# A change to a kernel

A Trainium2 kernel in raw Bass. Each change is traced through the code before it is run; then its result is given, and at the end why.

## The inputs

From the reference program:

~~~python
kernel_name = 'mk_conv_attn_hybrid_d2_conv_nchw512_r2_37b21f'
~~~

The reference program's inputs, by name, type and shape:

~~~text
x: float32 [16, 256, 32, 32]
L0_conv_Wq: float32 [32, 256]
L0_conv_bq: float32 [32]
L0_conv_Wk: float32 [32, 256]
L0_conv_bk: float32 [32]
L0_conv_Wv: float32 [32, 256]
L0_conv_bv: float32 [32]
L0_conv_Wo: float32 [256, 32]
L0_conv_bo: float32 [256]
L0_conv_gamma: float32 [1]
L1_attn_K1_w: float32 [256, 256]
L1_attn_K1_b: float32 [256]
L1_attn_Q1_w: float32 [256, 256]
L1_attn_K2_w: float32 [256, 256]
L1_attn_K2_b: float32 [256]
L1_attn_Q2_w: float32 [256, 256]
L1_attn_V_w: float32 [256, 256]
L1_attn_lambda_q1: float32 [8, 1]
L1_attn_lambda_k1: float32 [8, 1]
L1_attn_lambda_q2: float32 [8, 1]
L1_attn_lambda_k2: float32 [8, 1]
L1_attn_gn_w: float32 [256]
L1_attn_gn_b: float32 [256]
L1_attn_out_w: float32 [256, 256]
L1_attn_out_b: float32 [256]
L1_ffn_router: float32 [256, 8]
L1_ffn_shared_gate: float32 [256, 128]
L1_ffn_shared_up: float32 [256, 128]
L1_ffn_shared_down: float32 [128, 256]
L1_ffn_W_gate: float32 [8, 256, 128]
L1_ffn_W_up: float32 [8, 256, 128]
L1_ffn_W_down: float32 [8, 128, 256]
~~~

## The kernel

This version passes the check below.

~~~python
from contextlib import ExitStack
import numpy as np
import concourse.bass as bass
from concourse import mybir
F32 = mybir.dt.float32
F32R = mybir.dt.float32r
ACT = mybir.ActivationFunctionType
ALU = mybir.AluOpType
AX = mybir.AxisListType
P = 128
B, C, N = 16, 256, 1024
CT = C // P
NT = N // P
HALF = 512
NH = N // HALF
CR = 32
NR = N // P
HEADS, HD = 8, 32
UNITS = 2 * HEADS
SCALE = float(HD) ** -0.5
E, HID = 8, 128
NE = E + 1
CQ = 256
AUX = 96
KS = AUX + 2
NST, NP, NS = 4, 4, 2
PAIRS = NT // 2
SUMMED = UNITS * PAIRS - 1
LN_EPS = 1e-5
W_QK = 0
W_V = W_QK + 4 * CT * C
W_O = W_V + CT * C
W_R = W_O + CT * C
W_GU = W_R + CT * E
W_SEL = W_GU + NE * 2 * CT * HID
W_SPLIT = W_SEL + E
F_QKV = 0
F_DOWN = F_QKV + CT * 3 * CR
F_WO = F_DOWN + NE * C
F_ID = F_WO + C
F_BLK = F_ID + P
F_IDX = F_BLK + P
F_VEC = F_IDX + NT * E
(V_BVK, V_BO, V_GAM, V_K1B, V_K2B, V_GNW, V_GNB, V_OUTB, V_LAM, V_BQ) = (
    0, 1, 3, 4, 6, 8, 10, 12, 14, 46)
F_ALL = F_VEC + V_BQ + CR
AHEAD = NT + 5
PROJ_UNIT = 5
def ring_order():
    before = [("proj", t) for t in range(4)] + [("score", 0, q) for q in range(NT)] + [("turn", 0)]
    before += [("score", *divmod(n, NT)) for n in range(NT, AHEAD)]
    beside = {}
    for u in range(UNITS):
        for kt in range(NT):
            beside[u, kt] = [("turn", u + 1)] if kt == 4 and u + 1 < UNITS else []
            n = u * NT + kt + AHEAD
            if n < UNITS * NT:
                beside[u, kt].append(("score", *divmod(n, NT)))
            if u == PROJ_UNIT and kt % 2:
                beside[u, kt].append(("proj", 4 + kt // 2))
    return before, beside
BEFORE, BESIDE = ring_order()
RING = BEFORE + [item for place in sorted(BESIDE) for item in BESIDE[place]]
RING_AT = {item: n for n, item in enumerate(RING)}
SLOT_USES = [len(range(s, UNITS, NST)) for s in range(NST)]
STACK_DMAS, AUX_DMAS = 5, 2
DVE_STEPS = 144
def build(nc, x, w_split, w_full, out):
    ctx = ExitStack()
    with ctx:
        def sb(name, shape, dt=F32):
            return ctx.enter_context(nc.sbuf_tensor(name, shape, dt))
        def sem(name):
            return ctx.enter_context(nc.semaphore(name))
        wh = sb("w_hi", [P, W_SPLIT], F32R)
        wl = sb("w_lo", [P, W_SEL], F32R)
        wf = sb("w_full", [P, F_ALL])
        ones = sb("ones", [P, CR])
        gbo = sb("gamma_bo", [P, CT])
        nlam = sb("minus_lambda", [P, HEADS])
        xin = sb("x_tile", [P, CT, N])
        res = sb("residual", [P, CT, N])
        xh = sb("act_hi", [P, CT, N], F32R)
        xl = sb("act_lo", [P, CT, N], F32R)
        stage = sb("stage", [P, 2, 4, N])
        stack = sb("stack", [P, NST, 2, N], F32R)
        probs = sb("probs", [P, NP, N])
        psums = sb("prob_sums", [P, NS, N])
        vt = sb("v_tokens", [P, NT, C])
        ocm = xin
        oh = sb("o_head", [P, 2, CQ])
        rec = sb("recip_sum", [P, CQ])
        comb_t = stack[:, NST - 1, 0, :]
        nm = sb("minus_max", [P, 2, NT])
        mrow = sb("max_rows", [NT, 2, 2, P], F32R)
        small = sb("small", [P, 160])
        route = sb("route", [P, 6, NT * E])
        ot = route[:, 0:4, :].rearrange("p a n -> p (a n)")
        flat = stage[:, :, :, :].rearrange("p a t n -> p (a t n)")
        xt = flat[:, 0:NT * C].rearrange("p (t c) -> p t c", t=NT)
        vk_sb = flat[0:2 * CR, 4096:4096 + N]
        qt_sb = flat[:, 5120:5120 + NR * CR].rearrange("p (r c) -> p r c", r=NR)
        kt_sb = flat[:, 5376:5376 + NR * CR].rearrange("p (r c) -> p r c", r=NR)
        a2_sb = flat[0:CR, 5632:5632 + C]
        at_sb = flat[0:CR, 5888:5888 + 5 * CR].rearrange("p (a c) -> p a c", a=5)
        on_sb = flat[:, 0:CT * N].rearrange("p (t n) -> p t n", t=CT)
        th = flat[:, 0:2 * HALF].rearrange("p (s n) -> p s n", s=2)
        hid = flat[:, 1024:1024 + 2 * HALF].rearrange("p (s n) -> p s n", s=2)
        gu = flat[:, 2048:2048 + HALF]
        guu = flat[:, 2560:2560 + HALF]
        lrow = flat[:, 3072:3072 + N]
        ps = ctx.enter_context(nc.psum_tensor("psum", [P, 8, HALF], F32))
        def wide(slot):
            return ps[:, 2 * slot:2 * slot + 2, :]
        def ident():
            return wf[:, F_ID:F_ID + P]
        def vec(c, n=1, rows=P):
            return wf[0:rows, F_VEC + c:F_VEC + c + n]
        def conv_small(c):
            return small[0:CR, 32 + c:33 + c]
        raw_in, full_in, setup = sem("raw_weights_in"), sem("full_weights_in"), sem("setup_done")
        setup_step = sem("setup_step")
        filled = sem("constants_filled")
        x_in, x_used, y_out = sem("x_in"), sem("x_used"), sem("y_out")
        step = sem("dve_step")
        q_full, q_ready, vk_full, vk_ready = sem("conv_q_filled"), sem("conv_q_ready"), sem("conv_vk_filled"), sem("conv_vk_ready")
        kt_in, a_full, a_max, a_exp = sem("conv_keys_in"), sem("conv_scores_filled"), sem("conv_max"), sem("conv_exp")
        a_rec, a_ready, a2_full, a2_ready = sem("conv_recip"), sem("conv_probs_ready"), sem("conv_wo_filled"), sem("conv_wo_ready")
        c_full = sem("conv_filled")
        t_full, t_var, t_sd, t_rs = sem("tokens_filled"), sem("ln_var"), sem("ln_sd"), sem("ln_rstd")
        n_act, n_dve = sem("ln_normed_act"), sem("ln_normed_dve")
        back_full, back_hi, back_lo = sem("back_filled"), sem("back_hi"), sem("back_lo")
        v_full, v_ready = sem("v_filled"), sem("v_ready")
        ring_full, ring_free = sem("ring_filled"), sem("ring_free")
        proj_hi = sem("proj_hi")
        stack_in = [sem(f"stack_in{s}") for s in range(NST)]
        aux_in = [sem(f"aux_in{s}") for s in range(NST)]
        st_full, p_ready, pv_done = sem("st_filled"), sem("probs_ready"), sem("pv_done")
        pair_ready, ones_done = sem("pair_ready"), sem("ones_done")
        o_free, oh_ready = sem("o_free"), sem("o_head_ready")
        o_in = [sem(f"o_in{s}") for s in range(2)]
        g_stat, g_full, g_var, g_sd, g_coef = sem("gn_stat"), sem("gn_filled"), sem("gn_var"), sem("gn_sd"), sem("gn_coefficients")
        on_ready, on_hi, on_lo = sem("on_ready"), sem("on_hi"), sem("on_lo")
        y1_full, y1_ready = sem("y1_filled"), sem("y1_ready")
        r_full, r_rows, r_z, r_exp, r_comb = sem("router_filled"), sem("router_rows"), sem("router_z"), sem("router_exp"), sem("combine_ready")
        cb_full, cb_hi, cb_lo = sem("combine_filled"), sem("combine_hi"), sem("combine_lo")
        f_full, f_th, f_hid, f_down, f_out = (
            sem("ffn_filled"), sem("ffn_tanh"), sem("ffn_hidden"), sem("ffn_down"), sem("ffn_out"))
        block = ctx.enter_context(nc.Block())
        @block.sync
        def _(sp):
            sp.dma_start(wf[:, :], w_full).then_inc(full_in, 16)
            sp.dma_start(flat[:, 0:W_SPLIT], w_split).then_inc(raw_in, 16)
            sp.dma_start(xin[:, :, :], x[0].rearrange("(t p) n -> p t n", p=P)).then_inc(x_in, 16)
            def load_keys(n):
                sp.wait_ge(vk_ready, n * NH + NH)
                sp.dma_start(kt_sb.rearrange("p r c -> p (r c)"), vk_sb[CR:2 * CR, :]
                             .rearrange("p (a n) -> p a n", a=4)).then_inc(kt_in, 16)
            load_keys(0)
            def batch(b, following):
                def load_stack(u):
                    s, rows, m = u % NST, slice(HD * (u // 2 % 4), HD * (u // 2 % 4) + HD), u % 2
                    st = stack[:, s, :, :].bitcast(F32)
                    q_parts = ((st[HD:2 * HD, 0, :], stage[rows, 1, 2 * m, :]),
                               (st[2 * HD:3 * HD, 0, :], stage[rows, 0, 2 * m, :]))
                    k_parts = ((st[0:HD, :, :], stage[rows, 0, 2 * m:2 * m + 2, :]),
                               (st[HD:2 * HD, 1, :], stage[rows, 0, 2 * m + 1, :]),
                               (st[2 * HD:3 * HD, 1, :], stage[rows, 1, 2 * m + 1, :]))
                    for t, parts in ((2 * m, q_parts), (2 * m + 1, k_parts)):
                        if u % 8 < 2:
                            last = 3 if u == 9 else t
                            sp.wait_ge(ring_free, b * len(RING) + RING_AT["proj", 4 * (u // 8) + last] + 1)
                        elif u >= NST and t == 2 * m:
                            sp.wait_ge(pv_done, b * UNITS * NT + (u - NST + 1) * NT)
                        for dst, src in parts:
                            sp.dma_start(dst, src).then_inc(stack_in[s], 16)
                def load_aux(u):
                    sp.wait_ge(ring_free, b * len(RING) + RING_AT["turn", u] + 1)
                    for part in range(2):
                        sp.dma_start(stack[AUX + part:AUX + part + 1, u % NST, 0, :].bitcast(F32)
                                     .rearrange("p (t n) -> p t n", t=NT),
                                     mrow[:, u % 2, part, :].bitcast(F32)).then_inc(aux_in[u % NST], 16)
                def save_head(h):
                    sp.wait_ge(oh_ready, b * HEADS + h + 1)
                    for c in range(4):
                        sp.dma_start(ocm[HD * (h % 4):HD * (h % 4) + HD, h // 4, c * CQ:(c + 1) * CQ],
                                     oh[HD * c:HD * c + HD, h % 2, :]).then_inc(o_in[h % 2], 16)
                for u in (0, 1, 2, 3):
                    load_stack(u)
                load_aux(0)
                for u in range(UNITS):
                    if u and u - 1 + NST < UNITS:
                        load_stack(u - 1 + NST)
                    if u + 1 < UNITS:
                        load_aux(u + 1)
                    if u % 2 == 0 and u:
                        save_head(u // 2 - 1)
                save_head(HEADS - 1)
                sp.wait_ge(on_lo, b * NH * CT + NH * CT)
                sp.dma_start(xin[:, :, :], x[following].rearrange("(t p) n -> p t n", p=P)).then_inc(x_in, 16)
                load_keys(b + 1)
                for half in range(NH):
                    sp.wait_ge(f_out, b * NH * CT + NH * CT + CT * (half + 1))
                    cols = slice(half * HALF, (half + 1) * HALF)
                    sp.dma_start(out[b].rearrange("(t p) n -> p t n", p=P)[:, :, cols],
                                 res[:, :, cols]).then_inc(y_out, 16)
            with sp.Fori(0, B - 1) as b:
                batch(b, b + 1)
            batch(B - 1, B - 1)
            sp.wait_ge(y_out, (B + 1) * NH * 16)
        @block.gpsimd
        def _(pool):
            nc.gpsimd.memset(ones[:, :], 1.0).then_inc(filled, 1)
            pool.wait_ge(filled, 1)
            nc.gpsimd.memset(stack[AUX:P, :, :, :].bitcast(F32), 1.0).then_inc(filled, 1)
            with pool.Fori(0, B) as b:
                for n in range(SUMMED):
                    pool.wait_ge(p_ready, b * 2 * UNITS * NT + 4 * (n + 1))
                    if n >= NS:
                        pool.wait_ge(ones_done, b * UNITS * PAIRS + n - NS + 1)
                    nc.gpsimd.tensor_tensor(psums[:, n % NS, :], probs[:, 2 * n % NP, :],
                                            probs[:, (2 * n + 1) % NP, :], ALU.add).then_inc(pair_ready, 1)
        @block.scalar
        def _(act):
            act.wait_ge(raw_in, 16)
            nc.scalar.activation(wh[:, :], flat[:, 0:W_SPLIT], ACT.Copy).then_inc(setup, 1)
            act.wait_ge(full_in, 16)
            act.wait_ge(setup_step, 2)
            nc.scalar.activation(small[:, 16:32], small[:, 0:16], ACT.Exp).then_inc(setup_step, 1)
            def conv_vk(n, half):
                act.wait_ge(vk_full, n * NH + half + 1)
                nc.scalar.activation(vk_sb[:, half * HALF:(half + 1) * HALF], ps[0:2 * CR, 2 + 2 * half, :],
                                     ACT.Identity, bias=vec(V_BVK, rows=2 * CR)).then_inc(vk_ready, 1)
            def conv_exp(n):
                act.wait_ge(a_max, n + 1)
                nc.scalar.activation(at_sb[:, 0, :], ps[0:CR, 7, 0:CR], ACT.Exp, bias=conv_small(0),
                                     accum_out=conv_small(1)).then_inc(a_exp, 1)
            act.wait_ge(setup, 4)
            conv_vk(0, 0)
            conv_vk(0, 1)
            conv_exp(0)
            with act.Fori(0, B) as b:
                def layer_norm(i):
                    act.wait_ge(t_var, b * 2 + i + 1)
                    nc.scalar.activation(small[:, 64:72], small[:, 56:64], ACT.Sqrt).then_inc(t_sd, 1)
                    act.wait_ge(t_rs, b * 2 + i + 1)
                    for k in range(2):
                        for tt in (2 * k, 2 * k + 1):
                            last = nc.scalar.activation(
                                xt[:, tt, :], ps[:, 4 + k, (tt % 2) * C:(tt % 2 + 1) * C], ACT.Identity,
                                bias=small[:, 80 + tt:81 + tt], scale=small[:, 72 + tt:73 + tt])
                        last.then_inc(n_act, 1)
                    if i == 1:
                        conv_vk(b + 1, 0)
                    for k in range(4):
                        act.wait_ge(back_full, b * 8 + 4 * i + k + 1)
                        cols = slice((k // 2) * HALF, (k // 2 + 1) * HALF)
                        nc.scalar.activation(xh[:, k % 2, cols], ps[:, k, :], ACT.Copy).then_inc(back_hi, 1)
                layer_norm(0)
                def project(n):
                    g, t = divmod(n, 4)
                    act.wait_ge(ring_full, b * len(RING) + RING_AT["proj", n] + 1)
                    dst = stage[:, 0, t, :].bitcast(F32R)
                    src = wide(RING_AT["proj", n] % 2).rearrange("p h n -> p (h n)")
                    if t % 2 == 0:
                        ins = nc.scalar.activation(dst, src, ACT.Copy, scale=SCALE)
                    else:
                        ins = nc.scalar.activation(dst, src, ACT.Identity,
                                                   bias=vec((V_K1B, V_K2B)[t // 2] + g))
                    ins.then_inc(proj_hi, 1)
                for t in range(4):
                    project(t)
                for k in range(4):
                    act.wait_ge(v_full, b * 4 + k + 1)
                    nc.scalar.activation(vt[:, 2 * k:2 * k + 2, :],
                                         ps[:, 4 + k, :].rearrange("p (t c) -> p t c", t=2),
                                         ACT.Copy).then_inc(v_ready, 1)
                for u in range(UNITS):
                    for kt in range(NT):
                        k = u * NT + kt
                        if k >= NP:
                            act.wait_ge(pv_done, b * UNITS * NT + k - NP + 1)
                            if k % 2 == 0:
                                act.wait_ge(pair_ready, b * SUMMED + (k - NP) // 2 + 1)
                        for half in range(2):
                            act.wait_ge(st_full, b * 2 * UNITS * NT + 2 * k + half + 1)
                            nc.scalar.activation(probs[:, k % NP, half * HALF:(half + 1) * HALF],
                                                 ps[:, 4 + half, :], ACT.Exp).then_inc(p_ready, 1)
                        for item in BESIDE[u, kt]:
                            if item[0] == "proj":
                                if item[1] == 4:
                                    for s in range(NST):
                                        done = len(range(s, 8, NST))
                                        act.wait_ge(stack_in[s], (b * SLOT_USES[s] + done) * STACK_DMAS * 16)
                                project(item[1])
                act.wait_ge(g_var, b + 1)
                nc.scalar.activation(small[:, 104:106], small[:, 102:104], ACT.Sqrt).then_inc(g_sd, 1)
                act.wait_ge(g_coef, b + 1)
                for s in range(2):
                    act.wait_ge(o_in[s], (b + 1) * (HEADS // 2) * 4 * 16)
                for half in range(NH):
                    cols = slice(half * HALF, (half + 1) * HALF)
                    for t in range(CT):
                        nc.scalar.activation(xh[:, t, cols], ocm[:, t, cols], ACT.Identity, scale=small[:, 106 + t:107 + t],
                                             bias=small[:, 108 + t:109 + t]).then_inc(on_hi, 1)
                layer_norm(1)
                act.wait_ge(r_z, b + 1)
                nc.scalar.activation(route[:, 1, :], route[:, 0, :], ACT.Exp).then_inc(r_exp, 1)
                for i in range(NH * NE):
                    if i == 1:
                        act.wait_ge(cb_full, b + 1)
                        nc.scalar.activation(comb_t[0:E, :], ps[0:E, 0:2, :].rearrange("p h n -> p (h n)"),
                                             ACT.Copy).then_inc(cb_hi, 1)
                        conv_vk(b + 1, 1)
                    if i == NE + 1:
                        conv_exp(b + 1)
                    act.wait_ge(f_full, b * NH * NE + i + 1)
                    if i >= 2:
                        act.wait_ge(f_hid, b * NH * NE + i - 1)
                    nc.scalar.activation(th[:, i % 2, :], ps[:, 2 + 3 * (i % 2), :], ACT.Tanh,
                                         scale=0.5).then_inc(f_th, 1)
        @block.vector
        def _(dve):
            v = nc.vector
            dve.wait_ge(full_in, 16)
            lam = wf[:, F_VEC + V_LAM:F_VEC + V_LAM + 32].rearrange("p (m a h) -> p m a h", m=2, a=2)
            for m in range(2):
                v.tensor_tensor(small[:, 8 * m:8 * m + 8], lam[:, m, 0, :], lam[:, m, 1, :],
                                ALU.mult).then_inc(setup_step, 1)
            v.tensor_scalar(gbo[:, :], vec(V_BO, 2), vec(V_GAM), None, ALU.mult).then_inc(setup, 1)
            dve.wait_ge(setup_step, 3)
            v.tensor_tensor(small[:, 40:48], small[:, 24:32], small[:, 16:24], ALU.subtract).then_inc(setup_step, 1)
            dve.wait_ge(setup_step, 4)
            v.tensor_scalar(nlam[:, :], small[:, 40:48], -0.2, None, ALU.add).then_inc(setup, 1)
            dve.wait_ge(setup, 3)
            v.tensor_tensor(wl[:, :], flat[:, 0:W_SEL], wh[:, 0:W_SEL], ALU.subtract).then_inc(setup, 1)
            dve.wait_ge(setup, 4)
            v.memset(small[:, 0:1], 0.0).then_inc(f_out, NH * CT)
            v.memset(small[:, 1:2], 0.0).then_inc(y_out, NH * 16)
            def conv_q(n):
                dve.wait_ge(q_full, n + 1)
                v.tensor_tensor(qt_sb, ps[:, 1, 0:NR * CR].rearrange("p (r c) -> p r c", r=NR),
                                vec(V_BQ, CR).unsqueeze(1).broadcast_to([P, NR, CR]), ALU.add).then_inc(q_ready, 1)
            def conv_max(n):
                dve.wait_ge(a_full, n + 1)
                v.tensor_reduce(conv_small(0), ps[0:CR, 7, 0:CR], AX.X, ALU.max, negate=True).then_inc(a_max, 1)
            def conv_probs(n):
                dve.wait_ge(a_exp, n + 1)
                v.reciprocal(conv_small(2), conv_small(1)).then_inc(a_rec, 1)
                dve.wait_ge(a_rec, n + 1)
                v.tensor_scalar(at_sb[:, 1:5, :], at_sb[:, 0:1, :].broadcast_to([CR, 4, CR]), conv_small(2),
                                None, ALU.mult).then_inc(a_ready, 1)
            def conv_wo(n):
                dve.wait_ge(a2_full, n + 1)
                v.tensor_scalar(a2_sb, ps[0:CR, 7, 0:C], vec(V_GAM, rows=CR), None, ALU.mult).then_inc(a2_ready, 1)
            conv_q(0)
            conv_max(0)
            conv_probs(0)
            conv_wo(0)
            with dve.Fori(0, B) as b:
                taken = [0]
                def link(ins):
                    taken[0] += 1
                    ins.then_inc(step, 1)
                    dve.wait_ge(step, b * DVE_STEPS + taken[0])
                dve.wait_ge(y_out, b * NH * 16 + NH * 16)
                for k in range(4):
                    t, cols = k % 2, slice((k // 2) * HALF, (k // 2 + 1) * HALF)
                    dve.wait_ge(c_full, b * 4 + 1 + k)
                    v.scalar_tensor_tensor(res[:, t, cols], ps[:, k, :], gbo[:, t:t + 1], xin[:, t, cols],
                                           ALU.add, ALU.add).then_inc(x_used, 1)
                def layer_norm(i):
                    for k in range(4):
                        dve.wait_ge(t_full, b * 8 + 4 * i + k + 1)
                        for tt in (2 * k, 2 * k + 1):
                            v.bn_stats(small[:, 112 + 6 * (tt % 8):118 + 6 * (tt % 8)],
                                       ps[:, 4 + k, (tt % 2) * C:(tt % 2 + 1) * C]).then_inc(step, 1)
                            taken[0] += 1
                    dve.wait_ge(step, b * DVE_STEPS + taken[0])
                    even, odd = small[:, 113:160:6], small[:, 116:160:6]
                    link(v.tensor_tensor(small[:, 40:48], even, odd, ALU.add))
                    v.tensor_tensor(small[:, 48:56], small[:, 114:160:6], small[:, 117:160:6],
                                    ALU.add).then_inc(step, 1)
                    taken[0] += 1
                    link(v.tensor_tensor(small[:, 88:96], even, odd, ALU.subtract))
                    link(v.scalar_tensor_tensor(small[:, 88:96], small[:, 88:96], 0.25, small[:, 88:96],
                                                ALU.mult, ALU.mult))
                    link(v.tensor_scalar(small[:, 48:56], small[:, 48:56], 1.0 / C, LN_EPS, ALU.mult, ALU.add))
                    v.tensor_tensor(small[:, 56:64], small[:, 48:56], small[:, 88:96], ALU.add).then_inc(t_var, 1)
                    dve.wait_ge(t_sd, b * 2 + i + 1)
                    link(v.reciprocal(small[:, 72:80], small[:, 64:72]))
                    v.scalar_tensor_tensor(small[:, 80:88], small[:, 40:48], -0.5, small[:, 72:80],
                                           ALU.mult, ALU.mult).then_inc(t_rs, 1)
                    dve.wait_ge(t_rs, b * 2 + i + 1)
                    for k in range(2, 4):
                        for tt in (2 * k, 2 * k + 1):
                            last = v.tensor_scalar(xt[:, tt, :], ps[:, 4 + k, (tt % 2) * C:(tt % 2 + 1) * C],
                                                   small[:, 72 + tt:73 + tt], small[:, 80 + tt:81 + tt],
                                                   ALU.mult, ALU.add)
                        last.then_inc(n_dve, 1)
                    if i == 1:
                        conv_q(b + 1)
                    for k in range(4):
                        cols = slice((k // 2) * HALF, (k // 2 + 1) * HALF)
                        dve.wait_ge(back_hi, b * 8 + 4 * i + k + 1)
                        v.tensor_tensor(xl[:, k % 2, cols], ps[:, k, :], xh[:, k % 2, cols],
                                        ALU.subtract).then_inc(back_lo, 1)
                layer_norm(0)
                def ring_step(item):
                    n = RING_AT[item]
                    dve.wait_ge(ring_full, b * len(RING) + n + 1)
                    flat_in = wide(n % 2).rearrange("p h n -> p (h n)")
                    if item[0] == "proj":
                        t = item[1] % 4
                        dve.wait_ge(proj_hi, b * 8 + item[1] + 1)
                        dst, hi = stage[:, 1, t, :].bitcast(F32R), stage[:, 0, t, :]
                        bias = vec((V_K1B, V_K2B)[t // 2] + item[1] // 4)
                        v.scalar_tensor_tensor(dst, flat_in, SCALE if t % 2 == 0 else bias, hi,
                                               ALU.mult if t % 2 == 0 else ALU.add,
                                               ALU.subtract).then_inc(ring_free, 1)
                    elif item[0] == "score":
                        _, u, q = item
                        v.tensor_reduce(nm[:, u % 2, q:q + 1], flat_in, AX.X, ALU.max,
                                        negate=True).then_inc(ring_free, 1)
                    else:
                        u = item[1]
                        if u >= 2:
                            s = (u - 2) % NST
                            dve.wait_ge(aux_in[s], (b * SLOT_USES[s] + (u - 2) // NST + 1) * AUX_DMAS * 16)
                        rows = ps[0:NT, 2 * (n % 2), 0:P]
                        link(v.tensor_copy(mrow[:, u % 2, 0, :], rows))
                        v.tensor_tensor(mrow[:, u % 2, 1, :], rows, mrow[:, u % 2, 0, :],
                                        ALU.subtract).then_inc(ring_free, 1)
                def sum_recips(u, part):
                    dve.wait_ge(ones_done, b * UNITS * PAIRS + (u + 1) * PAIRS)
                    if u and part == 0:
                        dve.wait_ge(o_free, b * UNITS + u)
                    cols = slice(part * CQ // 2, (part + 1) * CQ // 2)
                    taken[0] += 1
                    v.reciprocal(rec[:, cols], ps[:, 6 + u % 2, CQ + cols.start:CQ + cols.stop]).then_inc(step, 1)
                def head_out(u):
                    h, bank = u // 2, 6 + u % 2
                    dve.wait_ge(step, b * DVE_STEPS + taken[0])
                    if u % 2 == 0:
                        if h >= 2:
                            dve.wait_ge(o_in[h % 2], (b * (HEADS // 2) + h // 2) * 4 * 16)
                        v.tensor_tensor(oh[:, h % 2, :], ps[:, bank, 0:CQ], rec[:, :], ALU.mult).then_inc(o_free, 1)
                    else:
                        v.scalar_tensor_tensor(ot[:, :], ps[:, bank, 0:CQ], nlam[:, h:h + 1], rec[:, :],
                                               ALU.mult, ALU.mult).then_inc(o_free, 1)
                        dve.wait_ge(o_free, b * UNITS + u + 1)
                        v.tensor_tensor(oh[:, h % 2, :], oh[:, h % 2, :], ot[:, :], ALU.add).then_inc(oh_ready, 1)
                        dve.wait_ge(oh_ready, b * HEADS + h + 1)
                        v.bn_stats(small[:, 112 + 6 * h:118 + 6 * h], oh[:, h % 2, :]).then_inc(step, 1)
                        taken[0] += 1
                for item in BEFORE:
                    ring_step(item)
                for u in range(UNITS + 1):
                    for kt in range(NT):
                        for item in BESIDE.get((u, kt), []):
                            ring_step(item)
                        if u and kt in (2, 3):
                            sum_recips(u - 1, kt - 2)
                        if u and kt == 5:
                            head_out(u - 1)
                dve.wait_ge(step, b * DVE_STEPS + taken[0])
                means = small[:, 113:160:3]
                v.tensor_copy(small[:, 0:16], means).then_inc(step, 1)
                taken[0] += 1
                link(v.tensor_tensor(small[:, 40:56], means, means, ALU.mult))
                link(v.scalar_tensor_tensor(small[:, 16:32], small[:, 114:160:3], 2.0 / CQ, small[:, 40:56],
                                            ALU.mult, ALU.add))
                v.tensor_reduce(small[:, 88:96], small[:, 0:32].rearrange("p (a n) -> p a n", n=4), AX.X,
                                ALU.add).then_inc(g_stat, 1)
                dve.wait_ge(g_full, b + 1)
                groups = ps[:, 0, 0:8].rearrange("p (a s) -> p a s", s=2)
                for side in range(2):
                    rows = slice(64 * side, 64 * side + 64)
                    v.tensor_copy(small[rows, 96:100], groups[rows, :, side]).then_inc(step, 1)
                    taken[0] += 1
                dve.wait_ge(step, b * DVE_STEPS + taken[0])
                link(v.tensor_tensor(small[:, 100:102], small[:, 96:98], small[:, 96:98], ALU.mult))
                link(v.tensor_tensor(small[:, 100:102], small[:, 98:100], small[:, 100:102], ALU.subtract))
                v.tensor_scalar(small[:, 102:104], small[:, 100:102], LN_EPS, None, ALU.add).then_inc(g_var, 1)
                dve.wait_ge(g_sd, b + 1)
                link(v.reciprocal(small[:, 106:108], small[:, 104:106]))
                link(v.tensor_tensor(small[:, 106:108], small[:, 106:108], vec(V_GNW, 2), ALU.mult))
                link(v.tensor_tensor(small[:, 108:110], small[:, 96:98], small[:, 106:108], ALU.mult))
                v.tensor_tensor(small[:, 108:110], vec(V_GNB, 2), small[:, 108:110], ALU.subtract).then_inc(g_coef, 1)
                dve.wait_ge(g_coef, b + 1)
                for s in range(2):
                    dve.wait_ge(o_in[s], (b + 1) * (HEADS // 2) * 4 * 16)
                for half in range(NH):
                    cols = slice(half * HALF, (half + 1) * HALF)
                    for t in range(CT):
                        v.tensor_scalar(on_sb[:, t, cols], ocm[:, t, cols], small[:, 106 + t:107 + t],
                                        small[:, 108 + t:109 + t], ALU.mult, ALU.add).then_inc(on_ready, 1)
                    for t in range(CT):
                        dve.wait_ge(on_ready, b * NH * CT + half * CT + t + 1)
                        dve.wait_ge(on_hi, b * NH * CT + half * CT + t + 1)
                        v.tensor_tensor(xl[:, t, cols], on_sb[:, t, cols], xh[:, t, cols],
                                        ALU.subtract).then_inc(on_lo, 1)
                for k in range(4):
                    t, cols = k % 2, slice((k // 2) * HALF, (k // 2 + 1) * HALF)
                    dve.wait_ge(y1_full, b * 4 + k + 1)
                    v.scalar_tensor_tensor(res[:, t, cols], ps[:, k, :], vec(V_OUTB + t), res[:, t, cols],
                                           ALU.add, ALU.add).then_inc(y1_ready, 1)
                layer_norm(1)
                def r3(i):
                    return route[:, i, :].rearrange("p (t e) -> p t e", t=NT)
                def wide8(col):
                    return small[:, col:col + NT].unsqueeze(2).broadcast_to([P, NT, E])
                dve.wait_ge(r_full, b * 2 + 1)
                v.tensor_copy(lrow, ps[:, 0:2, :].rearrange("p h n -> p (h n)")).then_inc(r_rows, 1)
                dve.wait_ge(r_full, b * 2 + 2)
                lg = ps[:, 0, 0:NT * E].rearrange("p (t e) -> p t e", t=NT)
                link(v.tensor_reduce(small[:, 0:8], lg, AX.X, ALU.max, negate=True))
                v.tensor_tensor(r3(0), lg, wide8(0), ALU.add).then_inc(r_z, 1)
                dve.wait_ge(r_exp, b + 1)
                link(v.tensor_reduce(small[:, 0:8], r3(1), AX.X, ALU.add))
                link(v.reciprocal(small[:, 8:16], small[:, 0:8]))
                link(v.tensor_tensor(r3(0), r3(1), wide8(8), ALU.mult))
                idx = wf[:, F_IDX:F_IDX + NT * E].rearrange("p (t e) -> p t e", t=NT)
                source = 0
                for rank in range(2):
                    link(v.tensor_reduce(small[:, 0:8], r3(source), AX.X, ALU.max))
                    link(v.tensor_tensor(r3(1), r3(source), wide8(0), ALU.is_equal))
                    link(v.tensor_tensor(r3(1), r3(1), idx, ALU.mult))
                    link(v.tensor_reduce(small[:, 8:16], r3(1), AX.X, ALU.max))
                    link(v.tensor_tensor(r3(2 + rank), r3(1), wide8(8), ALU.is_equal))
                    if rank == 0:
                        link(v.scalar_tensor_tensor(r3(4), r3(2), -2.0, r3(0), ALU.mult, ALU.add))
                        source = 4
                link(v.tensor_tensor(r3(2), r3(2), r3(3), ALU.add))
                v.tensor_tensor(r3(5), r3(2), r3(0), ALU.mult).then_inc(r_comb, 1)
                for i in range(NH * NE):
                    half, e = divmod(i, NE)
                    if i == 1:
                        dve.wait_ge(cb_hi, b + 1)
                        v.tensor_tensor(comb_t[32:32 + E, :], ps[0:E, 0:2, :].rearrange("p h n -> p (h n)"),
                                        comb_t[0:E, :], ALU.subtract).then_inc(cb_lo, 1)
                    if i == NE + 1:
                        conv_max(b + 1)
                        conv_probs(b + 1)
                    if i == NE + 2:
                        conv_wo(b + 1)
                    bank = 2 + 3 * (i % 2)
                    dve.wait_ge(f_th, b * NH * NE + i + 1)
                    if i:
                        dve.wait_ge(f_hid, b * NH * NE + i)
                    link(v.scalar_tensor_tensor(gu, th[:, i % 2, :], 1.0, ps[:, bank, :], ALU.add, ALU.mult))
                    if i >= 2:
                        dve.wait_ge(f_down, b * NH * NE + i - 1)
                    if e == 0:
                        v.scalar_tensor_tensor(hid[:, i % 2, :], gu, 0.5, ps[:, bank + 1, :],
                                               ALU.mult, ALU.mult).then_inc(f_hid, 1)
                    else:
                        link(v.tensor_tensor(guu, gu, ps[:, bank + 1, :], ALU.mult))
                        v.tensor_tensor(hid[:, i % 2, :], guu, ps[:, bank + 2, :], ALU.mult).then_inc(f_hid, 1)
                    if e == NE - 1:
                        dve.wait_ge(f_down, b * NH * NE + i + 1)
                        for t in range(CT):
                            cols = slice(half * HALF, (half + 1) * HALF)
                            v.tensor_tensor(res[:, t, cols], ps[:, t, :], res[:, t, cols],
                                            ALU.add).then_inc(f_out, 1)
                assert taken[0] == DVE_STEPS, taken[0]
        @block.tensor
        def _(pe):
            mm = nc.tensor.matmul
            def split_mm(dst, w, wn, act_cols, first=True, last=True):
                n, ins = 0, None
                for kt in range(CT):
                    for wt, xx in ((wh, xh), (wl, xh), (wh, xl)):
                        ins = mm(dst, wt[:, w + kt * wn[0]:w + kt * wn[0] + wn[1]], xx[:, kt, act_cols],
                                 start=(first and n == 0), stop=(last and n == 3 * CT - 1))
                        n += 1
                return ins
            pe.wait_ge(full_in, 16)
            pe.wait_ge(setup, 4)
            pe.wait_ge(filled, 2)
            wqvk = wf[:, F_QKV:F_QKV + CT * 3 * CR].rearrange("p (t w) -> p t w", t=CT)
            def conv_q(n):
                pe.wait_ge(x_in, n * 16 + 16)
                xq = xin[:, :, :].rearrange("p t (m r) -> p t r m", r=NR)
                for r in range(NR):
                    for kt in range(CT):
                        last = mm(ps[:, 1, r * CR:(r + 1) * CR], xq[:, kt, r, :], wqvk[:, kt, 0:CR],
                                  start=(kt == 0), stop=(kt == CT - 1))
                last.then_inc(q_full, 1)
            def conv_vk(half):
                for kt in range(CT):
                    last = mm(ps[0:2 * CR, 2 + 2 * half, :], wqvk[:, kt, CR:3 * CR],
                              xin[:, kt, half * HALF:(half + 1) * HALF], start=(kt == 0), stop=(kt == CT - 1))
                last.then_inc(vk_full, 1)
            def conv_scores(n):
                pe.wait_ge(q_ready, n + 1)
                pe.wait_ge(kt_in, n * 16 + 16)
                for r in range(NR):
                    last = mm(ps[0:CR, 7, 0:CR], qt_sb[:, r, :], kt_sb[:, r, :], start=(r == 0), stop=(r == NR - 1))
                last.then_inc(a_full, 1)
            def conv_wo(n):
                pe.wait_ge(a_ready, n + 1)
                mm(ps[:, 7, 0:C], at_sb[:, 1:5, :].rearrange("p a c -> p (a c)"), wf[0:CR, F_WO:F_WO + C],
                   start=True, stop=True).then_inc(a2_full, 1)
            conv_q(0)
            for half in range(NH):
                conv_vk(half)
            conv_scores(0)
            conv_wo(0)
            with pe.Fori(0, B) as b:
                pe.wait_ge(f_out, b * NH * CT + NH * CT)
                pe.wait_ge(a2_ready, b + 1)
                for k in range(4):
                    mm(ps[:, k, :], a2_sb[:, (k % 2) * P:(k % 2 + 1) * P],
                       vk_sb[0:CR, (k // 2) * HALF:(k // 2 + 1) * HALF], start=True, stop=True).then_inc(c_full, 1)
                def layer_norm(i):
                    for tt in range(NT):
                        if tt % 4 == 0:
                            pe.wait_ge((x_used, y1_ready)[i], b * 4 + tt // 2 + 2)
                        for ct in range(CT):
                            last = nc.tensor.transpose(ps[:, 4 + tt // 2, (tt % 2) * C + ct * P:(tt % 2) * C + ct * P + P],
                                                       res[:, ct, tt * P:(tt + 1) * P], ident())
                        if tt % 2:
                            last.then_inc(t_full, 1)
                    if i == 1:
                        conv_q(b + 1)
                        conv_vk(0)
                    pe.wait_ge(n_act, b * 4 + 2 * i + 2)
                    pe.wait_ge(n_dve, b * 4 + 2 * i + 2)
                    for k in range(4):
                        if i and k == 1:
                            pe.wait_ge(q_ready, b + 2)
                        if i and k == 2:
                            pe.wait_ge(vk_ready, b * NH + NH + 1)
                        for q in range(4):
                            tt = 4 * (k // 2) + q
                            last = nc.tensor.transpose(ps[:, k, q * P:(q + 1) * P],
                                                       xt[:, tt, (k % 2) * P:(k % 2 + 1) * P], ident())
                        last.then_inc(back_full, 1)
                layer_norm(0)
                def ring_step(item):
                    n = RING_AT[item]
                    if n >= 2:
                        pe.wait_ge(ring_free, b * len(RING) + n - 1)
                    slot = wide(n % 2)
                    if item[0] == "proj":
                        g, t = divmod(item[1], 4)
                        for half in range(NH):
                            if item[1] == 0:
                                pe.wait_ge(back_lo, b * 8 + 2 * half + 2)
                            last = split_mm(slot[:, half, :], W_QK + t * CT * C + g * P, (C, P),
                                            slice(half * HALF, (half + 1) * HALF))
                    elif item[0] == "score":
                        _, u, q = item
                        s = u % NST
                        if q == 0:
                            pe.wait_ge(stack_in[s], (b * SLOT_USES[s] + u // NST + 1) * STACK_DMAS * 16)
                        for half in range(NH):
                            last = mm(slot[:, half, :], stack[0:AUX, s, 0, q * P:(q + 1) * P],
                                      stack[0:AUX, s, 1, half * HALF:(half + 1) * HALF], start=True, stop=True)
                    else:
                        u = item[1]
                        pe.wait_ge(ring_free, b * len(RING) + RING_AT["score", u, NT - 1] + 1)
                        last = nc.tensor.transpose(slot[0:NT, 0, 0:P], nm[:, u % 2, :], ident())
                    last.then_inc(ring_full, 1)
                def weighted(u, kt):
                    h, k, bank = u // 2, u * NT + kt, 6 + u % 2
                    pe.wait_ge(p_ready, b * 2 * UNITS * NT + 2 * k + 2)
                    if kt == 0 and u >= 2:
                        pe.wait_ge(o_free, b * UNITS + u - 1)
                    for c in range(4):
                        last = mm(ps[HD * c:HD * c + HD, bank, 0:CQ], vt[:, kt, HD * h:HD * h + HD],
                                  probs[:, k % NP, c * CQ:(c + 1) * CQ], start=(kt == 0),
                                  stop=(kt == NT - 1), skip_group_check=True)
                    last.then_inc(pv_done, 1)
                def add_up(n):
                    u, pair = divmod(n, PAIRS)
                    pe.wait_ge(pair_ready, b * SUMMED + n + 1)
                    for c in range(4):
                        last = mm(ps[HD * c:HD * c + HD, 6 + u % 2, CQ:2 * CQ], ones[:, :],
                                  psums[:, n % NS, c * CQ:(c + 1) * CQ], start=False,
                                  stop=(pair == PAIRS - 1), skip_group_check=True)
                    last.then_inc(ones_done, 1)
                def values(tt):
                    n = 0
                    for kt in range(CT):
                        for xx, wt in ((xh, wh), (xh, wl), (xl, wh)):
                            last = mm(ps[:, 4 + tt // 2, (tt % 2) * C:(tt % 2 + 1) * C], xx[:, kt, tt * P:(tt + 1) * P],
                                      wt[:, W_V + kt * C:W_V + (kt + 1) * C], start=(n == 0), stop=(n == 5))
                            n += 1
                    if tt % 2:
                        last.then_inc(v_full, 1)
                for item in BEFORE:
                    ring_step(item)
                    if item[0] == "score" and item[1] == 0:
                        values(item[2])
                pe.wait_ge(v_ready, b * 4 + 4)
                for u in range(UNITS):
                    s = u % NST
                    pe.wait_ge(aux_in[s], (b * SLOT_USES[s] + u // NST + 1) * AUX_DMAS * 16)
                    for kt in range(NT):
                        k = u * NT + kt
                        for half in range(NH):
                            if k >= 1:
                                pe.wait_ge(p_ready, b * 2 * UNITS * NT + 2 * k + half - 1)
                            mm(ps[:, 4 + half, :], stack[0:KS, s, 1, kt * P:(kt + 1) * P],
                               stack[0:KS, s, 0, half * HALF:(half + 1) * HALF], start=True,
                               stop=True).then_inc(st_full, 1)
                        for item in BESIDE[u, kt]:
                            ring_step(item)
                        if k >= 1:
                            weighted(*divmod(k - 1, NT))
                        if k >= 3 and k % 2:
                            add_up((k - 3) // 2)
                weighted(UNITS - 1, NT - 1)
                for kt in (NT - 2, NT - 1):
                    for c in range(4):
                        last = mm(ps[HD * c:HD * c + HD, 7, CQ:2 * CQ], ones[:, :],
                                  probs[:, kt % NP, c * CQ:(c + 1) * CQ], start=False,
                                  stop=(kt == NT - 1), skip_group_check=True)
                last.then_inc(ones_done, 1)
                pe.wait_ge(g_stat, b + 1)
                mm(ps[:, 0, 0:8], wf[:, F_BLK:F_BLK + P], small[:, 88:96], start=True, stop=True).then_inc(g_full, 1)
                for k in range(4):
                    half = k // 2
                    pe.wait_ge(on_lo, b * NH * CT + CT * half + CT)
                    split_mm(ps[:, k, :], W_O + (k % 2) * P, (C, P),
                             slice(half * HALF, (half + 1) * HALF)).then_inc(y1_full, 1)
                layer_norm(1)
                for half in range(NH):
                    pe.wait_ge(back_lo, b * 8 + 4 + 2 * half + 2)
                    last = split_mm(ps[:, half, :], W_R, (E, P), slice(half * HALF, (half + 1) * HALF))
                last.then_inc(r_full, 1)
                pe.wait_ge(r_rows, b + 1)
                nc.tensor.transpose(ps[:, 0, 0:P], lrow[:, 0:P], ident())
                for tt in range(1, NT):
                    last = nc.tensor.transpose(ps[:, 0, tt * E:(tt + 1) * E], lrow[0:E, tt * P:(tt + 1) * P],
                                               wf[0:E, F_ID:F_ID + E])
                last.then_inc(r_full, 1)
                def down(i):
                    half, e = divmod(i, NE)
                    pe.wait_ge(f_hid, b * NH * NE + i + 1)
                    if e == 0 and half:
                        pe.wait_ge(f_out, b * NH * CT + NH * CT + CT * half)
                    for t in range(CT):
                        last = mm(ps[:, t, :], wf[:, F_DOWN + e * C + t * P:F_DOWN + e * C + (t + 1) * P],
                                  hid[:, i % 2, :], start=(e == 0), stop=(e == NE - 1))
                    last.then_inc(f_down, 1)
                for i in range(NH * NE):
                    half, e = divmod(i, NE)
                    cols = slice(half * HALF, (half + 1) * HALF)
                    if i == 2:
                        pe.wait_ge(vk_ready, b * NH + 2 * NH)
                    if i == NE + 1:
                        conv_scores(b + 1)
                    if i >= 2:
                        pe.wait_ge(f_hid, b * NH * NE + i - 1)
                    bank = 2 + 3 * (i % 2)
                    for part in range(2):
                        last = split_mm(ps[:, bank + part, :], W_GU + (2 * e + part) * CT * HID, (HID, HID), cols)
                    if i == 1:
                        pe.wait_ge(r_comb, b + 1)
                        for tt in range(NT):
                            last = nc.tensor.transpose(ps[0:E, tt // 4, (tt % 4) * P:(tt % 4 + 1) * P],
                                                       route[:, 5, tt * E:(tt + 1) * E], ident())
                        last.then_inc(cb_full, 1)
                        conv_vk(1)
                        pe.wait_ge(cb_lo, b + 1)
                    if i == NE + 2:
                        pe.wait_ge(a2_ready, b + 2)
                    if e:
                        last = mm(ps[:, bank + 2, :], wh[:, W_SEL + e - 1:W_SEL + e].broadcast_to([P, P]), comb_t[:, cols],
                                  start=True, stop=True)
                    last.then_inc(f_full, 1)
                    if i == NE + 1:
                        conv_wo(b + 1)
                    if i:
                        down(i - 1)
                down(NH * NE - 1)
def kernel(**inputs):
    import concourse.bacc as bacc
    from concourse.bass_utils import run_bass_kernel_spmd
    a = {k: np.asarray(v) for k, v in inputs.items()}
    def by_rows(w):
        return w.reshape(CT, P, -1).transpose(1, 0, 2).reshape(P, -1)
    def spread(vec):
        return np.broadcast_to(vec.reshape(1, -1), (P, vec.size))
    def column(vec):
        return vec.reshape(-1, P).T
    def pad(w):
        return np.concatenate([w, np.zeros((P - w.shape[0], w.shape[1]), np.float32)])
    L0, L1, L2 = "L0_conv_", "L1_attn_", "L1_ffn_"
    parts = [by_rows(a[L1 + n].T) for n in ("Q1_w", "K1_w", "Q2_w", "K2_w", "V_w", "out_w")]
    parts.append(by_rows(a[L2 + "router"]))
    parts += [by_rows(a[L2 + "shared_gate"]), by_rows(a[L2 + "shared_up"])]
    for e in range(E):
        parts += [by_rows(a[L2 + "W_gate"][e]), by_rows(a[L2 + "W_up"][e])]
    sel = np.zeros((P, E), np.float32)
    for e in range(E):
        sel[e, e] = sel[32 + e, e] = 0.5
    parts.append(sel)
    w_split = np.ascontiguousarray(np.concatenate(parts, 1))
    qvk = np.concatenate([a[L0 + "Wq"].T, a[L0 + "Wv"].T, a[L0 + "Wk"].T], 1)
    blk = np.full((P, P), 1 / (4 * P), np.float32)
    idx = np.tile(E - np.arange(E, dtype=np.float32), (P, NT))
    full = [by_rows(qvk), a[L2 + "shared_down"]] + [a[L2 + "W_down"][e] for e in range(E)]
    full += [pad(a[L0 + "Wo"].T), np.eye(P, dtype=np.float32), blk, idx]
    full += [pad(np.concatenate([a[L0 + "bv"], a[L0 + "bk"]])[:, None]), column(a[L0 + "bo"]),
             spread(a[L0 + "gamma"]), column(a[L1 + "K1_b"]), column(a[L1 + "K2_b"]), column(a[L1 + "gn_w"]),
             column(a[L1 + "gn_b"]), column(a[L1 + "out_b"])]
    full += [spread(a[L1 + "lambda_" + n]) for n in ("q1", "k1", "q2", "k2")] + [spread(a[L0 + "bq"])]
    w_full = np.ascontiguousarray(np.concatenate(full, 1))
    arrays = {"x_dram": np.ascontiguousarray(a["x"].reshape(B, C, N)), "w_split_dram": w_split,
              "w_full_dram": w_full}
    nc = bacc.Bacc("TRN2", target_bir_lowering=False, num_devices=1)
    args = [nc.dram_tensor(k, w.shape, mybir.dt.from_np(w.dtype), kind="ExternalInput").ap()
            for k, w in arrays.items()]
    out = nc.dram_tensor("y_dram", (B, C, N), F32, kind="ExternalOutput").ap()
    build(nc, *args, out)
    r = run_bass_kernel_spmd(nc, [arrays], core_ids=[0])
    return r.results[0]["y_dram"].reshape(B, C, 32, 32)
~~~

## The check

Each version is built for the chip and then run in the instruction-level simulator with its race detector on. The run must end, and the outputs must be finite and agree with the reference within bounds. A version can fail by a data race, a semaphore race, a deadlock, NaN or inf, wrong values, a read of memory that it has not written, or a refusal by the build. The simulator fills memory that was never written with NaN and refuses most reads of bytes that still belong to an earlier tile.

## Change 1, to the kernel above

~~~diff
--- before.py
+++ after.py
@@ -109,6 +109,7 @@
         gu = flat[:, 2048:2048 + HALF]
         guu = flat[:, 2560:2560 + HALF]
         lrow = flat[:, 3072:3072 + N]
+        last_out = flat[:, 3072:3072 + CT * HALF].rearrange("p (t n) -> p t n", t=CT)
         ps = ctx.enter_context(nc.psum_tensor("psum", [P, 8, HALF], F32))
         def wide(slot):
             return ps[:, 2 * slot:2 * slot + 2, :]
@@ -121,7 +122,8 @@
         raw_in, full_in, setup = sem("raw_weights_in"), sem("full_weights_in"), sem("setup_done")
         setup_step = sem("setup_step")
         filled = sem("constants_filled")
-        x_in, x_used, y_out = sem("x_in"), sem("x_used"), sem("y_out")
+        x_in, x_used = sem("x_in"), sem("x_used")
+        y_out = [sem(f"y_out{half}") for half in range(NH)]
         step = sem("dve_step")
         q_full, q_ready, vk_full, vk_ready = sem("conv_q_filled"), sem("conv_q_ready"), sem("conv_vk_filled"), sem("conv_vk_ready")
         kt_in, a_full, a_max, a_exp = sem("conv_keys_in"), sem("conv_scores_filled"), sem("conv_max"), sem("conv_exp")
@@ -203,11 +205,12 @@
                     sp.wait_ge(f_out, b * NH * CT + NH * CT + CT * (half + 1))
                     cols = slice(half * HALF, (half + 1) * HALF)
                     sp.dma_start(out[b].rearrange("(t p) n -> p t n", p=P)[:, :, cols],
-                                 res[:, :, cols]).then_inc(y_out, 16)
+                                 last_out if half else res[:, :, cols]).then_inc(y_out[half], 16)
             with sp.Fori(0, B - 1) as b:
                 batch(b, b + 1)
             batch(B - 1, B - 1)
-            sp.wait_ge(y_out, (B + 1) * NH * 16)
+            for half in range(NH):
+                sp.wait_ge(y_out[half], (B + 1) * 16)
         @block.gpsimd
         def _(pool):
             nc.gpsimd.memset(ones[:, :], 1.0).then_inc(filled, 1)
@@ -268,6 +271,7 @@
                         ins = nc.scalar.activation(dst, src, ACT.Identity,
                                                    bias=vec((V_K1B, V_K2B)[t // 2] + g))
                     ins.then_inc(proj_hi, 1)
+                act.wait_ge(y_out[1], b * 16 + 16)
                 for t in range(4):
                     project(t)
                 for k in range(4):
@@ -336,7 +340,8 @@
             v.tensor_tensor(wl[:, :], flat[:, 0:W_SEL], wh[:, 0:W_SEL], ALU.subtract).then_inc(setup, 1)
             dve.wait_ge(setup, 4)
             v.memset(small[:, 0:1], 0.0).then_inc(f_out, NH * CT)
-            v.memset(small[:, 1:2], 0.0).then_inc(y_out, NH * 16)
+            for half in range(NH):
+                v.memset(small[:, 1 + half:2 + half], 0.0).then_inc(y_out[half], 16)
             def conv_q(n):
                 dve.wait_ge(q_full, n + 1)
                 v.tensor_tensor(qt_sb, ps[:, 1, 0:NR * CR].rearrange("p (r c) -> p r c", r=NR),
@@ -363,7 +368,7 @@
                     taken[0] += 1
                     ins.then_inc(step, 1)
                     dve.wait_ge(step, b * DVE_STEPS + taken[0])
-                dve.wait_ge(y_out, b * NH * 16 + NH * 16)
+                dve.wait_ge(y_out[0], b * 16 + 16)
                 for k in range(4):
                     t, cols = k % 2, slice((k // 2) * HALF, (k // 2 + 1) * HALF)
                     dve.wait_ge(c_full, b * 4 + 1 + k)
@@ -561,8 +566,8 @@
                         dve.wait_ge(f_down, b * NH * NE + i + 1)
                         for t in range(CT):
                             cols = slice(half * HALF, (half + 1) * HALF)
-                            v.tensor_tensor(res[:, t, cols], ps[:, t, :], res[:, t, cols],
-                                            ALU.add).then_inc(f_out, 1)
+                            v.tensor_tensor(last_out[:, t, :] if half else res[:, t, cols], ps[:, t, :],
+                                            res[:, t, cols], ALU.add).then_inc(f_out, 1)
                 assert taken[0] == DVE_STEPS, taken[0]
         @block.tensor
         def _(pe):
~~~

### Trace

1. Hunks in order.
 - `last_out = flat[:, 3072:3072 + CT * HALF]`: a new view of `stage`, columns 3072 to 4095, shape [128, 2, 512].
 - `y_out` becomes a list of two semaphores.
 - SP: the half 1 store reads `last_out`, the half 0 store still reads `res`; each increments its own `y_out[half]`, and the final wait is on both at `(B + 1) * 16`.
 - ACT: new `act.wait_ge(y_out[1], b * 16 + 16)` before the first four `project` calls.
 - DVE setup: two memsets, `small[:, 1:2]` and `small[:, 2:3]`, each adding 16.
 - DVE loop top: waits only on `y_out[0]` at `b * 16 + 16`.
 - DVE tail: the last add of half 1 writes `last_out[:, t, :]` rather than `res`.

2. View and shapes. `flat` has 2·4·1024 = 8192 columns. `stage[:, 0, 3, :]` is exactly columns 3072 to 4095, so `last_out` is plane 3 of the first half of `stage`. The store's DRAM side is [128, 2, 512] for `[:, :, cols]`, and `last_out` is [128, 2, 512]. Partitions come from dim 0, with element steps inside the row. The add has one PSUM input, one SBUF input and an fp32 SBUF output, so VectorE takes at most one tensor from PSUM, as the Trainium skill's PSUM page requires. Legal.

3. Which other views touch columns 3072 to 4095? `xt` and `on_sb` are 0 to 2047; `th` 0 to 1023; `hid` 1024 to 2047; `gu` 2048 to 2559; `guu` 2560 to 3071; `vk_sb` 4096 to 5119; `qt_sb`, `kt_sb`, `a2_sb` and `at_sb` lie above 5119. The raw weights use 0 to 7703 in setup only. That leaves `lrow` (3072 to 4095) and projection plane 3.

4. Is `lrow` still being read when `last_out` is written? PE transposes `lrow` and then increments `r_full` to b·2 + 2. DVE runs `dve.wait_ge(r_full, b * 2 + 2)` before the router arithmetic, long before i = 17. Closed.

5. Is plane 3 still being read by `load_stack` when `last_out` is written? Units with m = 1 read `stage[rows, 0, 2 * m + 1, :]`, up to u = 15. PE waits `stack_in[s]` to its full count for that unit before its scores, and DVE consumes those scores through `ring_full`. Every stack load therefore lands before the attention ends, and i = 17 comes after it. Each stack slot has its own semaphore and the full multiple of 80 is awaited. Closed.

6. Write to store: DVE at i = 17 does two adds with `.then_inc(f_out, 1)`. Values for b = 0: the setup memset gives 4, half 0 gives 6, half 1 gives 8. SP waits b·4 + 4 + 2·(half + 1), which is 6 then 8. The half 1 DMA sees both tiles of `last_out` complete. For b = 15 the values are 66 and 68. Good.

7. Store to next overwrite. The next writer of columns 3072 to 4095 in batch b + 1 is ACT `project(3)`, whose `dst` is `stage[:, 0, 3, :]`. The new ACT wait needs (b + 1)·16 + 16. For b = 0: the memset supplies 16 and passes. For b = 1: 32, which needs the 16 of batch 0's half 1 store. For b = 15: 256 = 16 + 15·16. The full 16 per store is needed, so all its engines have read and landed. The earlier `layer_norm(0)` on ACT writes only `xt`, below 2048, and DVE's part of it writes `xt` too. Does another engine touch plane 3 ahead of that wait? DVE reads `stage[:, 0, t, :]` only after `proj_hi`; SP loads it only after `ring_free` of the projections. Both follow ACT. Closed.

8. `res` half 1 without a `y_out[1]` wait on DVE. No DMA reads `res` half 1 any more. The remaining reader is the DVE add at i = 17, and batch b + 1 writes `res` at k = 2, 3 after `c_full`, which PE raises only after `pe.wait_ge(f_out, b * NH * CT + NH * CT)`. For b = 1 that is 8, which includes both half 1 adds. The read is done before the write. PE's transposes of `res` ended before `t_full`, awaited by DVE.

9. `res` half 0. The store increments `y_out[0]`; DVE's wait at b = 1 is 32 = 16 + 16, met only when batch 0's store completes. It stands before all four writes. Covered.

10. Semaphore races. Can two stores on one semaphore be in flight? The half 0 store of b + 1 needs `f_out` of b + 1, which DVE reaches after its own wait on the half 0 store of b. The half 1 store of b + 1 needs `f_out` from DVE, which follows `f_th` and `proj_hi` from ACT, which follow ACT's wait on the half 1 store of b. One store per semaphore at a time, and the split removes any mixing of halves. The setup memset on `y_out[1]` is also ordered before the first store through ACT's b = 0 wait. The DMA page's warning on shared in-flight semaphores does not apply.

11. The new memset on `small[:, 2:3]`. These bytes held a lambda product written by DVE and read by ACT's `Exp` of `small[:, 0:16]`; DVE already waited `setup_step` 3 and 4 after it. The next writer is `v.tensor_copy(small[:, 0:16], means)`. DVE does not wait on `y_out[1]` itself, so is the memset complete? ACT waits on it before `project(0)`, and DVE waits `proj_hi` afterwards. Ordered. `conv_small` starts at column 32 and is untouched.

12. Deadlock. ACT in batch b + 1 waits for SP's half 1 store of b. SP has ahead of it only `load_keys(b + 1)`, needing both `vk_ready` increments, made by ACT at `layer_norm(1)` and i = 1 of batch b, then `f_out` of batch b. None needs anything that ACT does after the new wait. For the last batch, SP's calls run with integer 15, the same order. The final waits are 17·16 = 272 on each: 16 from the memset plus 16 stores. Met.

13. Values: the add computes PSUM plus `res` half 1 and only the destination moves. Nothing after reads `res` half 1 as the final output; the next batch overwrites it from `xin`. The store sends `last_out` to columns 512 to 1023 of `out[b]`. Correct.

14. No fault was found. The riskiest access is ACT's `project(3)` in batch b + 1 over plane 3 while the half 1 store may still read it; it is closed by `act.wait_ge(y_out[1], b * 16 + 16)`. The missing DVE wait on half 1 is covered by PE's `f_out` wait and `c_full`. The forecast is a pass.

Verdict before the run: it passes the check (chance of passing: 94 in 100).

### Result

The version passed the check.

## Why change 1 passed

A near version failed with a semaphore race:

~~~text
SemaphoreRace: DVE (I-8190) waits for semaphore $107 y_out >= 48, which can be met by SP (I-365) (incremented it to 48) and also by SP (I-373) (incremented it to 64): on hardware the wait may pass after either.
~~~

From that version to this one:

~~~diff
--- before.py
+++ after.py
@@ -123,5 +123,6 @@
         setup_step = sem("setup_step")
         filled = sem("constants_filled")
-        x_in, x_used, y_out = sem("x_in"), sem("x_used"), sem("y_out")
+        x_in, x_used = sem("x_in"), sem("x_used")
+        y_out = [sem(f"y_out{half}") for half in range(NH)]
         step = sem("dve_step")
         q_full, q_ready, vk_full, vk_ready = sem("conv_q_filled"), sem("conv_q_ready"), sem("conv_vk_filled"), sem("conv_vk_ready")
@@ -205,9 +206,10 @@
                     cols = slice(half * HALF, (half + 1) * HALF)
                     sp.dma_start(out[b].rearrange("(t p) n -> p t n", p=P)[:, :, cols],
-                                 last_out if half else res[:, :, cols]).then_inc(y_out, 16)
+                                 last_out if half else res[:, :, cols]).then_inc(y_out[half], 16)
             with sp.Fori(0, B - 1) as b:
                 batch(b, b + 1)
             batch(B - 1, B - 1)
-            sp.wait_ge(y_out, (B + 1) * NH * 16)
+            for half in range(NH):
+                sp.wait_ge(y_out[half], (B + 1) * 16)
         @block.gpsimd
         def _(pool):
@@ -270,5 +272,5 @@
                                                    bias=vec((V_K1B, V_K2B)[t // 2] + g))
                     ins.then_inc(proj_hi, 1)
-                act.wait_ge(y_out, b * NH * 16 + NH * 16)
+                act.wait_ge(y_out[1], b * 16 + 16)
                 for t in range(4):
                     project(t)
@@ -339,5 +341,6 @@
             dve.wait_ge(setup, 4)
             v.memset(small[:, 0:1], 0.0).then_inc(f_out, NH * CT)
-            v.memset(small[:, 1:2], 0.0).then_inc(y_out, NH * 16)
+            for half in range(NH):
+                v.memset(small[:, 1 + half:2 + half], 0.0).then_inc(y_out[half], 16)
             def conv_q(n):
                 dve.wait_ge(q_full, n + 1)
@@ -366,5 +369,5 @@
                     ins.then_inc(step, 1)
                     dve.wait_ge(step, b * DVE_STEPS + taken[0])
-                dve.wait_ge(y_out, b * NH * 16 + (NH - 1) * 16)
+                dve.wait_ge(y_out[0], b * 16 + 16)
                 for k in range(4):
                     t, cols = k % 2, slice((k // 2) * HALF, (k // 2 + 1) * HALF)
~~~

The easiest place to break was DVE's loop-top wait. It now waits for the half 0 store only, while the half 1 store may still be in flight until ACT reaches `project(0)`.

In the near version both stores incremented one `y_out`. Setup gave 32, the first store made 48 and the second 64. DVE's wait, `b * NH * 16 + (NH - 1) * 16`, is 48 at b = 1. The message says that SP (I-365) or SP (I-373) can meet it, so the half 1 store could pass the wait while the half 0 store still reads `res`.

The passing version gives each half its own semaphore: `.then_inc(y_out[half], 16)`. DVE's `y_out[0]` wait at 32 needs batch 0's half 0 store, and ACT's `act.wait_ge(y_out[1], b * 16 + 16)` needs its half 1 store before `project(3)` overwrites `last_out`. The setup memsets seed both.

The message shows the deciding rule: an increment that a wait did not count races when it can meet the wait in place of one that the wait counted and is ordered neither after the wait nor after the increments that the wait counted. The Trainium skill's DMA page gives the remedy used here: one semaphore per in-flight slot, not one per stream. What the near version would do on a chip was not run.

The trace in hindsight. The forecast was right. Steps 7 and 10 decided it: each semaphore has one store in flight, and ACT waits for the half 1 store before overwriting plane 3. Two statements are too narrow. Step 7: "on ACT writes only `xt`, below 2048"; it also writes `small[:, 64:72]` and `xh`, neither in `flat`. Step 12: "SP has ahead of it only `load_keys(b + 1)`"; the `on_lo` wait and the next `x` load stand ahead too, and that wait rests on batch b's work. Both closures hold. The recounted 32, 256 and 272 agree with the code. The pass settles the simulator's view of the dropped half 1 wait on DVE. No step rested on left-out lines.

To carry over. When a wait is relaxed to cover only the first of two DMAs that increment the same semaphore, check whether the second can supply the count, being ordered neither after the wait nor after the first. If it can, give each in-flight buffer its own semaphore, and place a wait before the next writer of each buffer.
